# A change to a kernel

A Trainium2 kernel in raw Bass. Each change is traced through the code before it is run; then its result is given, and at the end why.

## The inputs

From the reference program:

~~~python
kernel_name = 'mk_adaln_ffn_d4_seqx_r8_ae2f1e'
~~~

The reference program's inputs, by name, type and shape:

~~~text
x: float32 [128, 32, 512]
cond_128: float32 [128, 128]
fside_S_0: float32 [32]
L0_cond_W0: float32 [128, 128]
L0_cond_b0: float32 [128]
L0_cond_W1: float32 [128, 128]
L0_cond_b1: float32 [128]
L0_cond_W2: float32 [128, 8]
L0_cond_b2: float32 [8]
L0_cond_weight: float32 [8, 32, 32, 1]
L0_cond_bias_k: float32 [8, 32]
L0_ffn_W_base: float32 [512, 512]
L0_ffn_b_base: float32 [512]
L0_ffn_W_gate: float32 [8, 512]
L0_ffn_A: float32 [8, 16, 512]
L0_ffn_B: float32 [8, 512, 16]
L1_cond_weight: float32 [32, 8, 9]
L1_cond_c_weight: float32 [32, 128]
L1_ffn_W_base: float32 [512, 512]
L1_ffn_b_base: float32 [512]
L1_ffn_W_router: float32 [8, 512]
L1_ffn_A_stack: float32 [8, 16, 512]
L1_ffn_B_stack: float32 [8, 512, 16]
L2_cond_W0: float32 [128, 128]
L2_cond_b0: float32 [128]
L2_cond_W1: float32 [128, 128]
L2_cond_b1: float32 [128]
L2_cond_W2: float32 [128, 8]
L2_cond_b2: float32 [8]
L2_cond_weight: float32 [8, 32, 32, 1]
L2_cond_bias_k: float32 [8, 32]
L2_ffn_rmsnorm_weight: float32 [512]
L2_ffn_Wg: float32 [1376, 512]
L2_ffn_Wu: float32 [1376, 512]
L2_ffn_Wd: float32 [512, 1376]
L3_cond_W0: float32 [128, 128]
L3_cond_b0: float32 [128]
L3_cond_W1: float32 [128, 128]
L3_cond_b1: float32 [128]
L3_cond_W2: float32 [128, 8]
L3_cond_b2: float32 [8]
L3_cond_weight: float32 [8, 32, 32, 1]
L3_cond_bias_k: float32 [8, 32]
L3_ffn_base_W: float32 [512, 512]
L3_ffn_base_b: float32 [512]
L3_ffn_router_W: float32 [15, 512]
L3_ffn_router_b: float32 [15]
L3_ffn_A: float32 [8, 16, 512]
L3_ffn_B: float32 [8, 512, 16]
L3_ffn_expert_map: int32 [15]
~~~

## The kernel

This version passes the check below. Parts that the changes do not touch are left out, as marked.

~~~python
import concourse.bass as bass
from concourse import mybir
from contextlib import ExitStack
P = 128
SAMPLES, CH, H = 128, 32, 512
ROWS = SAMPLES * CH
TILES = ROWS // P
SPT = P // CH
KH = H // P
EXPERTS, RANK = 8, 16
ER = EXPERTS * RANK
ROUTED = 15
INNER = 1376
ICH = 344
# ... lines 15 to 17 left out
PH = 4
NJ = H // PH
# ... lines 20 to 24 left out
NW = {l: H + ER + PADLOG[l] for l in (0, 1, 3)}
SCALING = {0: 1.0, 1: 2.0, 3: 2.0}
MLPS = (0, 2, 3)
MLPW = 2 * P + EXPERTS + 2
AGG = CH * CH
FIRST_LOOP, LAST_LOOP = 6, 30
STEPS = TILES + 4
GUK = (2 * INNER + P - 1) // P
GU_LAST = 2 * INNER - (GUK - 1) * P
UNITS = GUK + KH
GROUPS = GUK // 2 + KH
QSETS, QPARTS = 4, 3
WSLOTS = 3
# ... lines 38 to 47 stand in the diff
        self.at = base + off if isinstance(base, int) else self.value(1, 0)
    def value(self, mult, add):
        key = (mult, mult * self.off + add)
        if key in self.known:
            return self.known[key]
        return self.base * mult + key[1]
    def back(self, n):
        return Tile(self.base, self.off - n, self.known)
    def live(self):
        return not isinstance(self.at, int) or 0 <= self.at < TILES
def after(eng, sem, tile, per=1, step=None):
    if isinstance(tile.at, int):
        assert tile.at < TILES
        if tile.at < 0:
            return
    eng.wait_ge(sem, tile.value(per, per if step is None else step))
def landed(eng, sems, tile):
    if isinstance(tile.at, int) and tile.at < 0:
        return
    eng.wait_ge(sems[tile.par], tile.value(8, 16 - 8 * tile.par))
def after_last(eng, *uses):
    for sem, tile in uses:
        if tile.live():
            return after(eng, sem, tile)
def at(ap, tile, n=1):
    return ap[bass.ds(tile.value(n, 0), n)]
def build(nc, d):
# ... lines 75 to 78 left out
    with ctx:
        def sb(name, shape, dt=fp32):
            return ctx.enter_context(nc.sbuf_tensor(name, shape, dt))
        def sem(name):
            return ctx.enter_context(nc.semaphore(name))
        agg_dram = {l: nc.dram_tensor(f"agg{l}", (TILES, P, CH), fp32, kind="Internal").ap() for l in MLPS}
        aggb_dram = {l: nc.dram_tensor(f"aggb{l}", (TILES, P), fp32, kind="Internal").ap() for l in MLPS}
        scales_dram = nc.dram_tensor("scales", (1, (GUK + KH) * P), fp32, kind="Internal").ap()
        w_hi = {l: sb(f"w{l}_hi", [P, KH, NW[l]], fp32r) for l in (0, 1, 3)}
        w_lo = {l: sb(f"w{l}_lo", [P, KH, NW[l]], fp32r) for l in (0, 1, 3)}
# ... lines 89 to 91 left out
        wgu = sb("wgu", [P, KH, 2 * INNER], bf16)
# ... lines 93 to 98 left out
        cond_bias = sb("cond_bias", [P, 3, TILES])
        ident = sb("ident", [P, P])
# ... lines 101 to 107 left out
        xs_hi = {l: sb(f"xs{l}_hi", [P, H], fp32r) for l in MLPS}
        xs_lo = {l: sb(f"xs{l}_lo", [P, H], fp32r) for l in MLPS}
        aw = {l: [sb(f"aw{l}_{b}", [P, CH]) for b in range(2)] for l in MLPS}
        bd = sb("bd", [P, SPT, CH])
        bd_hi = {l: sb(f"bd{l}_hi", [P, P], fp32r) for l in MLPS}
        bd_lo = {l: sb(f"bd{l}_lo", [P, P], fp32r) for l in MLPS}
        cset_hi = [sb(f"c_hi_{b}", [P, KH, P], fp32r) for b in range(2)]
# ... lines 115 to 123 left out
        q_t = sb("q_t", [P, KH, P], bf16)
# ... lines 125 to 144 left out
        bias_col = {l: [sb(f"bias_col{l}_{b}", [P, 1]) for b in range(2)] for l in MLPS}
# ... lines 146 to 170 left out
        bias_rows = part(3 * P, TILES).rearrange("p (m n) -> p m n", m=3)
        assert taken[0] <= KH * INNER
# ... lines 173 to 179 left out
        down_am = sb("down_am", [P, KH, QPARTS])
        wscale_t = sb("wscale_t", [UNITS, P])
        bank = {n: ctx.enter_context(nc.psum_tensor(n, [P, H], fp32))
                for n in ("X1", "X2", "X3", "G", "U", "HB", "YA", "YB")}
        ybank = {0: bank["YA"], 1: bank["YB"], 3: bank["YA"]}
        hb = bank["HB"]
        HT = 256
        in_mlp, in_cond, in_ctx, in_mix, in_rows, in_map, in_c2 = (
            sem(n) for n in ("in_mlp", "in_cond", "in_ctx", "in_mix", "in_rows", "in_map", "in_c2"))
        in_w = [sem(f"in_w{b}") for b in range(WSLOTS)]
        in_q = [sem(f"in_q{b}") for b in range(QSETS)]
        in_scales = sem("in_scales")
        agg_out = [sem(f"agg_out{l}") for l in MLPS]
        scales_out, scales_mm, scales_ok = sem("scales_out"), sem("scales_mm"), sem("scales_ok")
        in_x0 = [sem(f"in_x0_{b}") for b in range(2)]
        in_aw = {l: [sem(f"in_aw{l}_{b}") for b in range(2)] for l in MLPS}
        out_stored = [sem(f"out_stored{b}") for b in range(2)]
        pool_const, ident_ok, blocks_ok, iota_ok, member_ok, pads_ok = (
            sem(n) for n in ("pool_const", "ident_ok", "blocks_ok", "iota_ok", "member_ok", "pads_ok"))
        net_mm, net_act, att_dve, mix_mm, ctx_mm, ctx_ok, c2_mm, c2_ok = (
            sem(n) for n in ("net_mm", "net_act", "att_dve", "mix_mm", "ctx_mm", "ctx_ok", "c2_mm", "c2_ok"))
        mix_ev = [sem(f"mix_ev{l}") for l in MLPS]
        w_hi_ok, w_lo_ok = sem("w_hi_ok"), sem("w_lo_ok")
        q_am, q_all, q_s, q_max, q_mm, q_ev = (sem(n) for n in ("q_am", "q_all", "q_s", "q_max", "q_mm", "q_ev"))
        q_scaled = [sem(n) for n in ("q_scaled_act", "q_scaled_dve")]
        hi_ok, lo_ok, bd_full, bd_hi_ok, bd_lo_ok, cond_mm = (
            {l: sem(f"{n}{l}") for l in MLPS} for n in ("xs_hi", "xs_lo", "bd_full", "bd_hi", "bd_lo", "cond_mm"))
        cf_ok, ct_mm = ({l: sem(f"{n}{l}") for l in (0, 3)} for n in ("cf_ok", "ct_mm"))
        col_ok = {l: sem(f"col_ok{l}") for l in MLPS}
        c_hi_ok, c_lo_ok, hl_mm, y_done, rt, exp_ok, hw_ok, hwt_mm, hwt_hi_ok, hwt_lo_ok, y_mm, xb_ok, x_ok = (
            {l: sem(f"{n}{l}") for l in (0, 1, 3)} for n in (
                "c_hi", "c_lo", "hl_mm", "y_done", "rt", "exp_ok", "hw_ok", "hwt_mm", "hwt_hi", "hwt_lo", "y_mm",
                "xb_ok", "x_ok"))
        t1_mm, xt_ok, t1b_mm, xp_hi_ok, xp_lo_ok, cv_mm, cz_ok, t1c_mm = (
            sem(n) for n in ("t1_mm", "xt_ok", "t1b_mm", "xp_hi", "xp_lo", "cv_mm", "cz_ok", "t1c_mm"))
        cw_ok, sq_ok, st, rms_ok, tq_mm, qt_ok = (sem(n) for n in ("cw_ok", "sq_ok", "st", "rms_ok", "tq_mm", "qt_ok"))
        am_done, rq = (sem(n) for n in ("am_done", "rq"))
        g_mm, u_mm, g_ok, silu_ok, u_ok, h_ok, am_ok = (
            sem(n) for n in ("g_mm", "u_mm", "g_ok", "silu", "u_ok", "h_ok", "am_ok"))
        st2, r2_ok, tq2_mm, q2t_ok, dn_mm, x3s_ok, x3_ok = (
            sem(n) for n in ("st2", "r2_ok", "tq2_mm", "q2t_ok", "dn_mm", "x3s_ok", "x3_ok"))
        pieces = []
        for l in (0, 1, 3):
            if l == 1:
                pieces.append((d["conv_w"].rearrange("p a n -> p (a n)"),
                               conv_hi[:, :, :].rearrange("p a n -> p (a n)"),
                               conv_lo[:, :, :].rearrange("p a n -> p (a n)"), 3 * P))
# ... lines 227 to 233 stand in the diff
                out = []
                for a in range(2):
                    u = 2 * g + a
# ... lines 237 to 242 left out
        def part_target(g, a):
# ... lines 244 to 246 left out
            return wd[:, a * KH:a * KH + cols // P, (u - GUK) * P:(u - GUK + 1) * P]
# ... lines 248 to 250 left out
        for g in range(GROUPS):
            parts_before.append(parts_before[-1] + len(parts_of(g)))
            act_before.append(act_before[-1] + scaled_by_act(g))
            loads.append(16 * sum(len(parts_of(h)) for h in range(g % QSETS, g + 1, QSETS)))
        QBANKS = ("G", "U", "X3")
        MIXBANKS = (("G", "U"), ("X1", "X2"), ("HB", "X3"))
# ... lines 257 to 262 left out
        def _(sp):
            sp.dma_start(mlp[:, :, :], d["mlp"]).then_inc(in_mlp, 16)
            sp.dma_start(cond_t[:, :], d["cond_t"]).then_inc(in_cond, 16)
            sp.dma_start(b2row[:, :, :].rearrange("p a b -> p (a b)"),
                         d["b2"].broadcast_to((P, 3 * EXPERTS))).then_inc(in_mlp, 16)
            for n in range(6):
                sp.dma_start(mix[n], d["mix"][:, n // 2, (n % 2) * H:(n % 2 + 1) * H]).then_inc(in_mix, 16)
            sp.dma_start(mixb[:, :, :], d["mix"][:, :, AGG:AGG + CH]).then_inc(in_mix, 16)
            sp.dma_start(ctx_w, d["ctx_w"]).then_inc(in_ctx, 16)
            sp.dma_start(ctx_b[:, :], d["ctx_b"]).then_inc(in_ctx, 16)
            def piece(n):
                src, _, _, w = pieces[n]
                if n >= WSLOTS:
                    sp.wait_ge(w_hi_ok, n - WSLOTS + 1)
                    sp.wait_ge(w_lo_ok, n - WSLOTS + 1)
                sp.dma_start(wslot[n % WSLOTS][:, 0:w], src).then_inc(in_w[n % WSLOTS], 16)
            sp.dma_start(map_i[:, :], d["expert_map"].broadcast_to((P, ROUTED))).then_inc(in_map, 16)
            for n in range(WSLOTS):
                piece(n)
            sp.dma_start(x0[0][:, :], d["x"][0:P]).then_inc(in_x0[0], 16)
            for r, (name, dst) in enumerate((("bias0", bias[0]), ("bias1", bias[1]), ("bias3", bias[3]),
# ... lines 284 to 298 stand in the diff
                k = MLPS.index(l)
                sp.wait_ge(agg_out[k], 48)
                after(sp, bd_full[l], t.back(2))
                sp.dma_start(aw[l][t.par][:, :], at(agg_dram[l], t).rearrange("t p o -> (t p) o")).then_inc(
                    in_aw[l][t.par], 16)
            def load_next(t):
                if t.live() and not (isinstance(t.at, int) and t.at == 0):
                    after(sp, x_ok[0], t.back(2))
                    sp.dma_start(x0[t.par][:, :], at(d["x"], t, P)).then_inc(in_x0[t.par], 16)
# ... lines 308 to 310 left out
            def store(t):
                if not t.live():
                    return
                after(sp, x_ok[3], t)
                sp.dma_start(at(d["out"], t, P), x3[t.par]).then_inc(out_stored[t.par], 16)
            def step(base, off, known=None):
                i = Tile(base, off, known)
                load_next(i.back(-1))
                store(i.back(4))
            def group(g):
                if g < QSETS:
                    for m in range(3):
                        sp.wait_ge(agg_out[m], 48)
                else:
# ... lines 325 to 350 stand in the diff
            sp.wait_ge(q_mm, parts_before[GROUPS])
            sp.dma_start(wgu_s[:, :], scales_dram[:, 0:2 * INNER].broadcast_to((P, 2 * INNER))).then_inc(in_scales, 16)
            sp.dma_start(wd_s[:, :], scales_dram[:, GUK * P:].broadcast_to((P, H))).then_inc(in_scales, 16)
            for i in range(3, FIRST_LOOP):
                step(i - i % 2, i % 2)
            with sp.Fori(FIRST_LOOP, LAST_LOOP, 2) as i:
                known = {(1, c): sp.snap(i + c) for c in range(-5, 3)}
                known |= {(P, c * P): sp.snap(i * P + c * P) for c in (-4, -3, 1, 2)}
                step(i, 0, known)
                step(i, 1, known)
            for i in range(LAST_LOOP, STEPS):
                step(i - i % 2, i % 2)
            for b in range(2):
                sp.wait_ge(out_stored[b], 16 * (TILES // 2))
        @block.gpsimd
        def _(pool):
            g = nc.gpsimd
            g.memset(ident[:, :], 0.0).then_inc(pool_const, 1)
# ... lines 369 to 372 left out
            g.affine_select(out=ident[:, :], in_=ident[:, :], compare_op=ALU.not_equal, fill=1.0, base=0,
                            pattern=[[-1, P]], channel_multiplier=1).then_inc(ident_ok, 1)
            g.affine_select(out=blocks[:, :, :], in_=blocks[:, :, :], compare_op=ALU.is_ge, fill=0.0, base=0,
                            pattern=[[-CH, SPT], [0, CH]], channel_multiplier=1).then_inc(pool_const, 1)
            pool.wait_ge(pool_const, 3)
            g.affine_select(out=blocks[:, :, :], in_=blocks[:, :, :], compare_op=ALU.is_ge, fill=0.0, base=CH - 1,
# ... lines 379 to 406 left out
            def x0_low(t):
                if not t.live():
                    return
                landed(pool, in_x0, t)
                low(0, t, x0[t.par][:, :], (xs_hi[0][:, :], hi_ok[0]), (xs_lo[0][:, :], lo_ok[0]))
# ... lines 412 to 426 left out
            def step(base, off):
                i = Tile(base, off)
                t1, t2, t3, t4 = (i.back(n) for n in (1, 2, 3, 4))
                gated(3, t3)
                add_bias(0, i, x0[i.par][:, :], (hi_ok[0], lo_ok[0]))
                add_bias(3, t4, x3[t4.par], (hi_ok[3], lo_ok[3]))
                kernels(0, i.back(-1))
                kernels(3, t4.back(-1))
                add_bias(1, t1, x1[t1.par][:, :], (t1_mm,))
                if t2.live():
                    after(pool, st, t2, 6, 1)
                    g.tensor_tensor(rms[:, :], ms[:, :], neg_half[:, :], ALU.pow).then_inc(rms_ok, 1)
                if t3.live():
                    after(pool, x3s_ok, t3)
                    g.tensor_tensor(x3[t3.par], x3[t3.par], x2[t3.par][:, :], ALU.add).then_inc(x3_ok, 1)
                    after(pool, x3_ok, t3)
                    low(3, t3, x3[t3.par], (xs_hi[3][:, :], hi_ok[3]), (xs_lo[3][:, :], lo_ok[3]))
                kernels(2, t2.back(-1))
                x0_low(i.back(-1))
                gated(0, t2)
# ... lines 447 to 454 stand in the diff
                step(i - i % 2, i % 2)
            with pool.Fori(FIRST_LOOP, LAST_LOOP, 2) as i:
                step(i, 0)
                step(i, 1)
            for i in range(LAST_LOOP, STEPS):
                step(i - i % 2, i % 2)
        @block.scalar
        def _(act):
            s = nc.scalar
            def split_hi(n):
                _, hi, _, w = pieces[n]
                act.wait_ge(in_w[n % WSLOTS], 16 * (n // WSLOTS + 1))
                s.activation(hi, wslot[n % WSLOTS][:, 0:w], ACT.Copy).then_inc(w_hi_ok, 1)
            act.wait_ge(in_mlp, 32)
# ... lines 469 to 479 left out
            for n in range(2):
                split_hi(n)
            for m in range(3):
                act.wait_ge(mix_mm, 3 * m + 1)
                s.activation(mixed[m][0], bank[MIXBANKS[m][0]][:, :], ACT.Copy).then_inc(mix_ev[m], 1)
            act.wait_ge(ctx_mm, 1)
            act.wait_ge(in_ctx, 32)
            s.activation(conv_bias[:, :], bank["YA"][:, 0:P], ACT.Identity, bias=ctx_b[:, :]).then_inc(ctx_ok, 1)
            for n in range(2, piece_end[0]):
                split_hi(n)
# ... lines 490 to 495 left out
            def cond_out(l, t):
# ... lines 497 to 499 left out
                after(act, col_ok[l], t)
                s.activation(c_full[l], bank["X2" if l == 0 else "X3"][:, :], ACT.Identity,
                             bias=bias_col[l][t.par][:, :]).then_inc(cf_ok[l], 1)
            def c_high(l, t):
# ... lines 504 to 510 left out
                s.activation(c_hi[l][:, :, :].rearrange("p a b -> p (a b)"), bank["X2" if l == 0 else "X3"][:, :],
# ... lines 512 to 532 left out
                v = gu[:, c % 2, 0, :]
                s.activation(v, v, ACT.Silu, scale=s1[t.par][:, :]).then_inc(silu_ok, 1)
            def step(base, off):
# ... lines 536 to 545 stand in the diff
                    for k in range(3):
                        v = hh[:, 4 * P * k:min(4 * P * (k + 1), INNER)]
                        s.activation(v, v, ACT.Identity, scale=s2inv[:, :], bias=MAGIC).then_inc(r2_ok, 1)
                if t2.live():
                    after(act, x_ok[1], t2)
# ... lines 551 to 557 stand in the diff
                    src = bank["GUG"[k]]
                    n = 4 if k < 2 else 2
                    out = q2_t[:, 4 * k:4 * k + n, :].rearrange("p a b -> p (a b)")
# ... lines 561 to 564 left out
                c_high(3, t4)
                if t1.live():
                    after(act, t1_mm, t1)
                    after(act, t1b_mm, t1.back(1))
# ... lines 569 to 574 left out
                if t1.live():
                    after(act, t1b_mm, t1)
                    after(act, cv_mm, t1.back(1))
# ... lines 578 to 591 stand in the diff
                    after(act, cond_mm[3], t3.back(1))
                    s.activation(xs_hi[3][:, :], x3[t3.par], ACT.Copy).then_inc(hi_ok[3], 1)
                if t2.live():
# ... lines 595 to 599 left out
                hwt_high(3, t4)
                if t1.live():
                    after(act, t1c_mm, t1)
                    after_last(act, (y_done[0], i), (y_done[1], t1.back(1)))
# ... lines 604 to 613 stand in the diff
                for a, (_, rows, cols, _, u) in enumerate(parts_of(g)):
                    n = parts_before[g] + a
                    act.wait_ge(q_mm, n + 1)
# ... lines 617 to 624 left out
            def quantise(n):
                if n >= 3:
                    evacuate(n - 3)
                if n == GROUPS + 1:
                    evacuate(n - 2)
                g = n - 1
                if 0 <= g < GROUPS:
                    act.wait_ge(q_max, g + 1)
                    for slot, rows, cols, _, u in parts_of(g)[0:scaled_by_act(g)]:
                        s.activation(slot[:, 0:cols], slot[:, 0:cols], ACT.Identity, scale=winv[:, u:u + 1],
# ... lines 635 to 645 stand in the diff
                step(i, 0)
                step(i, 1)
            for i in range(LAST_LOOP, STEPS):
                step(i - i % 2, i % 2)
        @block.vector
        def _(dve):
            v = nc.vector
            def split_lo(n):
                _, hi, lo, w = pieces[n]
                dve.wait_ge(w_hi_ok, n + 1)
                v.tensor_tensor(lo, wslot[n % WSLOTS][:, 0:w], hi.bitcast(fp32), ALU.subtract).then_inc(w_lo_ok, 1)
# ... lines 657 to 662 left out
            dve.wait_ge(in_map, 16)
# ... lines 664 to 667 left out
            dve.wait_ge(in_mlp, 32)
            dve.wait_ge(net_mm, 9)
            lgs = bank["X3"][:, 0:3 * EXPERTS].rearrange("p (m e) -> p m e", m=3)
# ... lines 671 to 684 left out
            for n in range(2):
                split_lo(n)
            for m in range(3):
                dve.wait_ge(mix_mm, 3 * m + 2)
# ... lines 689 to 699 stand in the diff
                after(dve, sq_ok if l == 2 else cf_ok[l], t.back(2))
                v.tensor_copy(bias_col[l][t.par][:, :],
                              cond_bias[:, MLPS.index(l), bass.ds(t.at, 1)]).then_inc(col_ok[l], 1)
            def c_low(l, t):
# ... lines 704 to 706 left out
                v.tensor_tensor(c_lo[l][:, :, :].rearrange("p a b -> p (a b)"), bank["X2" if l == 0 else "X3"][:, :],
# ... lines 708 to 805 left out
            def step(base, off):
                i = Tile(base, off)
                t1, t2, t3, t4 = (i.back(n) for n in (1, 2, 3, 4))
                largest(3, t3)
                if t3.live():
# ... lines 811 to 814 left out
                                    ALU.max).then_inc(st2, 1)
                    after(dve, st2, t3, 4, 2)
                    v.reciprocal(s2r[:, :], s2[t3.par][:, :]).then_inc(st2, 1)
# ... lines 818 to 832 stand in the diff
                    v.tensor_tensor(xs_lo[2][:, :], x2[t2.par][:, :], xs_hi[2][:, :].bitcast(fp32),
# ... lines 834 to 840 stand in the diff
                    after(dve, tq_mm, t2.back(1))
                    v.scalar_tensor_tensor(cw[:, :], bank["X1"][:, :], bias_col[2][t2.par][:, :], rmsw[:, :],
                                           ALU.add, ALU.mult).then_inc(cw_ok, 1)
# ... lines 844 to 849 left out
                if t1.live():
                    after(dve, xp_hi_ok, t1)
# ... lines 852 to 866 left out
                if t3.live():
                    after(dve, dn_mm, t3)
                    landed(dve, out_stored, t3.back(2))
# ... lines 870 to 876 stand in the diff
                    after(dve, t1c_mm, t1.back(1))
                    v.tensor_tensor(cz[:, :].rearrange("p (s j) -> p s j", s=SPT),
                                    bank["X2"][:, :].rearrange("p (s j) -> p s j", s=SPT),
                                    conv_bias[:, bass.ds(t1.at * SPT, SPT)][:, :, None].broadcast_to((P, SPT, NJ)),
                                    ALU.add).then_inc(cz_ok, 1)
                bias_column(0, i.back(-1))
                bias_column(3, t4.back(-1))
                if isinstance(t2.at, int) and t2.at == 0:
                    dve.wait_ge(in_scales, 32)
                gate_up(0, t2)
                hwt_low(3, t4)
                if t1.live():
                    after(dve, c_hi_ok[1], t1)
                    v.tensor_tensor(c_lo[1][:, :, :].rearrange("p r (s c) -> p s r c", s=SPT),
# ... lines 891 to 902 stand in the diff
                largest(2, t2)
                gate_up(3, t2)
            def quantise(g):
                if g == GROUPS:
                    dve.wait_ge(scales_mm, 1)
                    v.tensor_copy(wscale_t[:, :], bank["X1"][0:UNITS, 0:P]).then_inc(scales_ok, 1)
                if g >= GROUPS:
                    return
                parts = parts_of(g)
                down = g >= GUK // 2
                dve.wait_ge(in_q[g % QSETS], loads[g])
                dve.wait_ge(q_am, 1)
                for a, (slot, rows, cols, _, u) in enumerate(parts):
                    am_out = down_am[:, u - GUK, a:a + 1] if down else wam[0:rows, u:u + 1]
                    v.tensor_reduce(am_out, slot[0:rows, 0:cols], axis=AX.X, op=ALU.max,
                                    apply_absolute_value=True).then_inc(q_am, 1)
                dve.wait_ge(q_am, 1 + parts_before[g + 1])
                u, n = parts[0][4], 1 if down else 2
                if down:
                    v.tensor_reduce(wam[:, u:u + 1], down_am[:, u - GUK, :], axis=AX.X, op=ALU.max).then_inc(q_all, 1)
                    dve.wait_ge(q_all, u - GUK + 1)
                v.tensor_scalar(wscale[:, u:u + n], wam[:, u:u + n], 1.0 / QMAX, 1e-8, ALU.mult,
                                ALU.max).then_inc(q_s, 1)
                dve.wait_ge(q_s, g + 1)
                v.reciprocal(winv[:, u:u + n], wscale[:, u:u + n]).then_inc(q_max, 1)
                dve.wait_ge(q_max, g + 1)
# ... lines 929 to 942 stand in the diff
                step(i, 0)
                step(i, 1)
            for i in range(LAST_LOOP, STEPS):
                step(i - i % 2, i % 2)
        @block.tensor
        def _(pe):
            mm = nc.tensor.matmul
            tr = nc.tensor.transpose
            pe.wait_ge(in_mlp, 32)
            pe.wait_ge(in_cond, 16)
# ... lines 953 to 955 left out
            pe.wait_ge(in_ctx, 32)
# ... lines 957 to 961 left out
            for m in range(3):
                pe.wait_ge(net_act, m + 4)
                mm(bank["X3"][:, m * EXPERTS:(m + 1) * EXPERTS], h2[:, m * P:(m + 1) * P],
                   mlp[:, m, 2 * P:2 * P + EXPERTS], start=True, stop=True).then_inc(net_mm, 1)
            pe.wait_ge(ident_ok, 1)
            for m in range(3):
                pe.wait_ge(att_dve, 7 + m)
                tr(bank["HB"][0:8, m * P:(m + 1) * P], att[:, m, :], ident[:, :]).then_inc(net_mm, 1)
            pe.wait_ge(in_mix, 16 * 7)
            for m in range(3):
# ... lines 972 to 974 left out
                       stop=True).then_inc(mix_mm, 1)
                if m:
# ... lines 977 to 991 stand in the diff
                for s in (hi_ok[l], lo_ok[l], bd_hi_ok[l], bd_lo_ok[l]):
                    after(pe, s, t)
# ... lines 994 to 996 left out
            def turn_cond(l, t, b):
# ... lines 998 to 1000 left out
                for k in range(KH):
                    last = tr(bank[b][:, k * P:(k + 1) * P], c_full[l][:, k * P:(k + 1) * P], ident[:, :])
                last.then_inc(ct_mm[l], 1)
            def hidden_logits(l, t, free):
# ... lines 1005 to 1009 left out
                for k in range(KH):
                    last = mm3(hb[:, 0:NW[l] - H], c_hi[l][:, k, :], c_lo[l][:, k, :], w_hi[l][:, k, H:],
                               w_lo[l][:, k, H:], k == 0, k == KH - 1)
                last.then_inc(hl_mm[l], 1)
            def base(l, t, free, ks=range(KH)):
# ... lines 1015 to 1018 left out
                for k in ks:
                    last = mm3(ybank[l][:, :], c_hi[l][:, k, :], c_lo[l][:, k, :], w_hi[l][:, k, 0:H],
                               w_lo[l][:, k, 0:H], k == 0, False)
                if ks[-1] == KH - 1:
                    last.then_inc(y_done[l], 1)
            def hidden_t(l, t):
# ... lines 1025 to 1027 left out
                tr(hb[:, HT:HT + P], hw[:, :], ident[:, :]).then_inc(hwt_mm[l], 1)
# ... lines 1029 to 1035 left out
            def turn_product(t, k):
# ... lines 1037 to 1042 left out
                for c in range(4 * k, min(4 * k + 4, IK)):
                    w = P if c < IK - 1 else ILAST
                    last = tr(dst[0:w, (c % 4) * P:(c % 4 + 1) * P], hh[:, c * P:c * P + w], ident[:, :])
                last.then_inc(tq2_mm, 1)
            def gate_up(c, t):
# ... lines 1048 to 1050 left out
                for w, b, ok, done in ((0, "G", g_ok, g_mm), (1, "U", u_ok, u_mm)):
# ... lines 1052 to 1055 left out
                    for k in range(KH):
                        at = w * INNER + c * ICH
                        last = mm(bank[b][:, 0:ICH], q_t[:, k, :], wgu[:, k, at:at + ICH], start=(k == 0),
                                  stop=(k == KH - 1))
                    last.then_inc(done, 1)
            def step(base_, off):
                i = Tile(base_, off)
# ... lines 1063 to 1076 stand in the diff
                turn_product(t3, 1)
                if t1.live():
                    after(pe, x_ok[0], t1)
                    after_last(pe, (c_lo_ok[0], i), (cz_ok, t2))
                    rows = x1[t1.par][:, :].rearrange("p (j q) -> p q j", q=PH)
                    for q in range(PH):
                        last = tr(bank["X2"][:, q * P:(q + 1) * P], rows[:, q, :], ident[:, :])
                    last.then_inc(t1_mm, 1)
                base(0, i, [(x_ok[3], i.back(5)), (x_ok[0], i.back(1))])
                turn_product(t3, 2)
                if t1.live():
                    after(pe, xt_ok, t1)
                    for s in range(SPT):
                        last = tr(bank["X2"][:, s * NJ:(s + 1) * NJ],
                                  xt[:, s, :, :].rearrange("p q c -> p (q c)"), ident[:, :])
                    last.then_inc(t1b_mm, 1)
                hidden_t(0, i)
                fill(i, 4, quantise)
                cond(2, t2, "X1", [(c_lo_ok[1], t2)])
                if t3.live():
                    after(pe, q2t_ok, t3, 4)
                    after_last(pe, (c_lo_ok[3], t4), (x3s_ok, t3.back(1)))
                    for c in range(IK):
                        w = P if c < IK - 1 else ILAST
                        last = mm(bank["X3"][:, :], q2_t[0:w, c, :], wd[0:w, c, :], start=(c == 0),
                                  stop=(c == IK - 1))
# ... lines 1103 to 1112 stand in the diff
                                   xp_lo[:, :, n:n + NJ], n == 0, n == 2)
                    last.then_inc(cv_mm, 1)
                if t2.live():
                    after(pe, rq, t2)
                    for k in range(KH):
                        last = tr(bank["X1"][:, k * P:(k + 1) * P], cw[:, k * P:(k + 1) * P], ident[:, :])
                    last.then_inc(tq_mm, 1)
                base(3, t4, [(x_ok[0], i), (x_ok[3], t4.back(1))], front)
                if isinstance(t2.at, int) and t2.at == 0:
                    pe.wait_ge(q_ev, parts_before[GROUPS])
                gate_up(0, t2)
                hidden_t(3, t4)
                if t1.live():
                    after(pe, cz_ok, t1)
                    after_last(pe, (qt_ok, t2), (c_lo_ok[1], t2))
                    for s in range(SPT):
                        last = tr(bank["X1"][:, s * P:(s + 1) * P], cz[:, s * NJ:(s + 1) * NJ], ident[:, :])
                    last.then_inc(t1c_mm, 1)
                fill(i, 6, quantise)
# ... lines 1132 to 1137 stand in the diff
                base(1, t1, [(x_ok[1], t2)], front)
                gate_up(3, t2)
            def quantise(g):
                if g == GROUPS:
                    pe.wait_ge(q_max, GROUPS)
                    pe.wait_ge(c_lo_ok[1], 1)
                    tr(bank["X1"][0:UNITS, 0:P], wscale[:, :], ident[:, :]).then_inc(scales_mm, 1)
                g -= 2
                if g < 0:
                    return
                for a, (slot, rows, cols, _, _) in enumerate(parts_of(g)):
                    by_act = a < scaled_by_act(g)
                    if by_act:
                        pe.wait_ge(q_scaled[0], act_before[g] + a + 1)
                    else:
                        pe.wait_ge(q_scaled[1], g + 1)
                    n = parts_before[g] + a
                    if n >= 3:
                        pe.wait_ge(q_ev, n - 2)
                    for k in range(0, cols, P):
                        w = min(P, cols - k)
                        last = tr(bank[QBANKS[n % 3]][0:w, k:k + rows], slot[0:rows, k:k + w], ident[0:rows, 0:rows])
# ... lines 1160 to 1175 stand in the diff
                step(i, 1)
            for i in range(LAST_LOOP, STEPS):
                step(i - i % 2, i % 2)
def kernel(**inputs):
# ... lines 1180 to 1185 left out
    def chunks(m):
        return m.reshape(KH, P, -1).transpose(1, 0, 2)
    w0 = np.concatenate([a["L0_ffn_W_base"], a["L0_ffn_A"].reshape(ER, H), a["L0_ffn_W_gate"]]).T
    w1 = np.concatenate([a["L1_ffn_W_base"], a["L1_ffn_A_stack"].reshape(ER, H), a["L1_ffn_W_router"]]).T
    w3 = np.concatenate([a["L3_ffn_base_W"], a["L3_ffn_A"].reshape(ER, H), a["L3_ffn_router_W"],
                         np.zeros((1, H), np.float32)]).T
    conv = np.zeros((3, PH, CH, PH, CH), np.float32)
    w = a["L1_cond_weight"]
    per = w.shape[1]
    for n in range(3):
        for q in range(PH):
            for r in range(PH):
                tap = PH * (n - 1) + q - r + TAPS // 2
                if 0 <= tap < TAPS:
                    for o in range(CH):
                        g = o // per
                        conv[n, q, g * per:(g + 1) * per, r, o] = w[o, :, tap]
    mlp = np.stack([np.concatenate([a[f"L{l}_cond_W0"], a[f"L{l}_cond_W1"], a[f"L{l}_cond_W2"],
                                    a[f"L{l}_cond_b0"][:, None], a[f"L{l}_cond_b1"][:, None]], axis=1)
                    for l in MLPS], axis=1)
    mix = np.stack([np.concatenate([a[f"L{l}_cond_weight"][..., 0].transpose(0, 2, 1).reshape(EXPERTS, AGG),
                                    a[f"L{l}_cond_bias_k"]], axis=1) for l in MLPS], axis=1)
    arrays = {
# ... lines 1209 to 1211 left out
        "b2": np.concatenate([a[f"L{l}_cond_b2"] for l in MLPS])[None],
# ... lines 1213 to 1215 left out
        "conv_w": conv.reshape(3, P, P).transpose(1, 0, 2),
        "w0": chunks(w0),
        "w1": w1.reshape(NJ, PH, -1),
# ... lines 1219 to 1241 left out
~~~

## The check

Each version is built for the chip and then run in the instruction-level simulator with its race detector on. The run must end, and the outputs must be finite and agree with the reference within bounds. A version can fail by a data race, a semaphore race, a deadlock, NaN or inf, wrong values, a read of memory that it has not written, or a refusal by the build. The simulator fills memory that was never written with NaN and refuses most reads of bytes that still belong to an earlier tile.

## Change 1, to the kernel above

~~~diff
--- before.py
+++ after.py
@@ -38,10 +38,14 @@
 FILLS = {0: 5, 1: 7, 2: 5}
 FIRST_FILL = {0: 0, 1: 5, 2: 12}
 assert GROUPS == 15
+PIECES0, PIECES = KH + 1, 3 * (KH + 1) + 1
 RT, RT3 = 10, 11
-def fill(i, place, quantise):
+def fill(i, place, quantise, split=None):
     if isinstance(i.at, int) and place <= FILLS.get(i.at, 0):
-        quantise(FIRST_FILL[i.at] + place - 1)
+        n = FIRST_FILL[i.at] + place - 1
+        quantise(n)
+        if split and PIECES0 + n < PIECES:
+            split(PIECES0 + n)
 class Tile:
     def __init__(self, base, off, known=None):
         self.base, self.off, self.par, self.known = base, off, off % 2, known or {}
@@ -227,7 +231,8 @@
             for k in range(KH):
                 pieces.append((d[f"w{l}"][:, k, :], w_hi[l][:, k, :], w_lo[l][:, k, :], NW[l]))
             pieces.append((d[f"b{l}"], b_hi[l][:, :], b_lo[l][:, :], H))
-        piece_end = {0: 5, 1: 11, 3: 16}
+        piece_end = {0: PIECES0, "conv": PIECES0 + 1, "w1": 2 * PIECES0, 1: 2 * PIECES0 + 1, 3: PIECES}
+        assert len(pieces) == PIECES
         def parts_of(g):
             slots = qslots[g % QSETS * QPARTS:]
             if g < GUK // 2:
@@ -284,15 +289,18 @@
                                              ("rmsw", rmsw))):
                 sp.dma_start(dst[:, :], d[name].broadcast_to((P, H))).then_inc(in_rows, 16)
             sp.dma_start(router_b[:, :], d["router_b"].broadcast_to((P, ROUTED))).then_inc(in_rows, 16)
-            for m, l in enumerate(MLPS):
+            for n in range(WSLOTS, piece_end[0]):
+                piece(n)
+            def mixed_out(m, l):
                 sp.wait_ge(mix_ev[m], 3)
                 for h in range(2):
                     sp.dma_start(agg_dram[l].rearrange("t (s i) o -> (t s) (i o)", s=SPT)[:, h * H:(h + 1) * H],
                                  mixed[m][h]).then_inc(agg_out[m], 16)
                 sp.dma_start(aggb_dram[l].rearrange("t (s o) -> (t s) o", s=SPT),
                              aggb_sb[:, m, :]).then_inc(agg_out[m], 16)
-            for n in range(WSLOTS, piece_end[0]):
-                piece(n)
+            def bias_back(m, l):
+                sp.wait_ge(agg_out[m], 48)
+                sp.dma_start(bias_rows[:, m, :], aggb_dram[l]).then_inc(in_c2, 16)
             def params(l, t):
                 if not t.live():
                     return
@@ -325,26 +333,25 @@
                     sp.wait_ge(q_mm, parts_before[g - QSETS + 1])
                 for slot, rows, cols, src, _ in parts_of(g):
                     sp.dma_start(slot[0:rows, 0:cols], src).then_inc(in_q[g % QSETS], 16)
-            for m, l in enumerate(MLPS):
-                sp.wait_ge(agg_out[m], 48)
-                sp.dma_start(bias_rows[:, m, :], aggb_dram[l]).then_inc(in_c2, 16)
+            mixed_out(0, 0)
+            mixed_out(1, 2)
+            bias_back(0, 0)
             load_next(Tile(0, 0))
+            mixed_out(2, 3)
+            bias_back(1, 2)
+            bias_back(2, 3)
             for g in range(QSETS):
                 group(g)
-            step(0, 0)
-            for n in range(piece_end[0], piece_end[0] + WSLOTS):
-                piece(n)
-            for g in range(QSETS, QSETS + 3):
-                group(g)
-            for n in range(piece_end[0] + WSLOTS, piece_end[1]):
-                piece(n)
-            step(0, 1)
-            for g in range(QSETS + 3, GROUPS - 1):
-                group(g)
-            for n in range(piece_end[1], piece_end[3]):
-                piece(n)
-            group(GROUPS - 1)
-            step(2, 0)
+            for i in range(3):
+                step(i - i % 2, i % 2)
+                if i == 0:
+                    for n in range(PIECES0, PIECES0 + WSLOTS):
+                        piece(n)
+                for n in range(FIRST_FILL[i], FIRST_FILL[i] + FILLS[i]):
+                    if QSETS <= n - 2 + QSETS < GROUPS:
+                        group(n - 2 + QSETS)
+                    if PIECES0 + n + WSLOTS < PIECES:
+                        piece(PIECES0 + n + WSLOTS)
             sp.wait_ge(scales_ok, 1)
             sp.dma_start(scales_dram.rearrange("a (c p) -> (a c) p", p=P), wscale_t[:, :]).then_inc(scales_out, 16)
             sp.wait_ge(scales_out, 16)
@@ -447,8 +454,8 @@
                 gated(1, t2)
                 gated(2, t2)
             pool.wait_ge(in_rows, 16 * 5)
+            x0_low(Tile(0, 0))
             kernels(0, Tile(0, 0))
-            x0_low(Tile(0, 0))
             step(0, 0)
             step(0, 1)
             for i in range(2, FIRST_LOOP):
@@ -536,10 +543,10 @@
                 i = Tile(base, off)
                 t1, t2, t3, t4 = (i.back(n) for n in (1, 2, 3, 4))
                 cond_out(0, i)
-                fill(i, 1, quantise)
+                fill(i, 1, quantise, split_hi)
                 hwt_high(1, t2)
                 c_high(0, i)
-                fill(i, 2, quantise)
+                fill(i, 2, quantise, split_hi)
                 cond_out(3, t4)
                 if t3.live():
                     after(act, st2, t3, 4)
@@ -551,7 +558,7 @@
                     after(act, cond_mm[2], t2.back(1))
                     s.activation(xs_hi[2][:, :], x2[t2.par][:, :], ACT.Copy).then_inc(hi_ok[2], 1)
                 exps(0, i)
-                fill(i, 3, quantise)
+                fill(i, 3, quantise, split_hi)
                 def product_out(k):
                     after(act, tq2_mm, t3, 3, k + 1)
                     after(act, dn_mm, t3.back(1))
@@ -578,14 +585,14 @@
                     s.activation(xp_hi[:, :, 1:1 + NJ], bank["X2"][:, :].rearrange("p (s j) -> p s j", s=SPT),
                                  ACT.Copy).then_inc(xp_hi_ok, 1)
                 hwt_high(0, i)
-                fill(i, 4, quantise)
+                fill(i, 4, quantise, split_hi)
                 if t2.live():
                     after(act, cw_ok, t2)
                     after(act, u_mm, t2.back(1), NCH)
                     s.activation(q_t[:, :, :].rearrange("p a b -> p (a b)"), bank["X1"][:, :], ACT.Square,
                                  bias=bias_col[2][t2.par][:, :], accum_out=ss[:, :]).then_inc(sq_ok, 1)
                 x0_high(i.back(-1))
-                fill(i, 5, quantise)
+                fill(i, 5, quantise, split_hi)
                 exps(3, t4)
                 if t3.live():
                     after(act, x3_ok, t3)
@@ -604,10 +611,10 @@
                     s.activation(c_hi[1][:, :, :].rearrange("p r (s c) -> p s r c", s=SPT),
                                  bank["X1"][:, :].rearrange("p (s r c) -> p s r c", s=SPT, r=PH),
                                  ACT.Copy).then_inc(c_hi_ok[1], 1)
-                fill(i, 6, quantise)
+                fill(i, 6, quantise, split_hi)
                 silu(1, t2)
                 exps(1, t1)
-                fill(i, 7, quantise)
+                fill(i, 7, quantise, split_hi)
                 silu(2, t2)
                 silu(3, t2)
             def evacuate(g):
@@ -635,11 +642,7 @@
                                      bias=MAGIC).then_inc(q_scaled[0], 1)
             x0_high(Tile(0, 0))
             step(0, 0)
-            for n in range(piece_end[0], piece_end[1]):
-                split_hi(n)
             step(0, 1)
-            for n in range(piece_end[1], piece_end[3]):
-                split_hi(n)
             for i in range(2, FIRST_LOOP):
                 step(i - i % 2, i % 2)
             with act.Fori(FIRST_LOOP, LAST_LOOP, 2) as i:
@@ -689,11 +692,14 @@
                 v.tensor_copy(mixed[m][1], bank[MIXBANKS[m][1]][:, :]).then_inc(mix_ev[m], 1)
                 dve.wait_ge(mix_mm, 3 * m + 3)
                 v.tensor_copy(aggb_sb[:, m, :], bank["YB"][:, m * P:m * P + CH]).then_inc(mix_ev[m], 1)
-            for n in range(2, piece_end[0]):
-                split_lo(n)
-            dve.wait_ge(c2_mm, 1)
-            v.tensor_copy(cond_bias[:, :, :].rearrange("p m t -> p (m t)"),
-                          bank["X3"][:, P:P + 3 * TILES]).then_inc(c2_ok, 1)
+            for m in range(3):
+                dve.wait_ge(c2_mm, m + 1)
+                v.tensor_copy(cond_bias[:, m, :], bank["X3"][:, P + m * TILES:P + (m + 1) * TILES]).then_inc(c2_ok, 1)
+                if m == 0:
+                    dve.wait_ge(c2_ok, 1)
+                    v.tensor_copy(bias_col[0][0][:, :], cond_bias[:, 0, 0:1]).then_inc(col_ok[0], 1)
+                    for n in range(2, piece_end[0]):
+                        split_lo(n)
             def bias_column(l, t):
                 if not t.live():
                     return
@@ -818,15 +824,15 @@
                     after(dve, st2, t3, 4, 3)
                     after(dve, r2_ok, t3.back(1), 3)
                     v.tensor_tensor(s2inv[:, :], s2r[:, :], s1[t3.par][:, :], ALU.mult).then_inc(st2, 1)
-                fill(i, 1, quantise)
+                fill(i, 1, quantise, split_lo)
                 hwt_low(1, t2)
                 c_low(0, i)
-                fill(i, 2, quantise)
+                fill(i, 2, quantise, split_lo)
                 residual(1, t2, x1[t2.par][:, :], x2[t2.par][:, :], [(x3_ok, t2.back(2))])
                 bias_column(2, t2)
                 router01_pick(0, i)
                 router01_weigh(0, i)
-                fill(i, 3, quantise)
+                fill(i, 3, quantise, split_lo)
                 if t2.live():
                     after(dve, hi_ok[2], t2)
                     after(dve, cond_mm[2], t2.back(1))
@@ -834,7 +840,7 @@
                                     ALU.subtract).then_inc(lo_ok[2], 1)
                 c_low(3, t4)
                 hwt_low(0, i)
-                fill(i, 4, quantise)
+                fill(i, 4, quantise, split_lo)
                 if t2.live():
                     after(dve, cond_mm[2], t2)
                     after(dve, col_ok[2], t2)
@@ -870,7 +876,7 @@
                     v.scalar_tensor_tensor(x3[t3.par], bank["X3"][:, :], s2[t3.par][:, :], wd_s[:, :], ALU.mult,
                                            ALU.mult).then_inc(x3s_ok, 1)
                 residual(0, i, x0[i.par][:, :], x1[i.par][:, :], [(x_ok[1], i.back(2))])
-                fill(i, 5, quantise)
+                fill(i, 5, quantise, split_lo)
                 router3(t4)
                 if t1.live():
                     after(dve, cv_mm, t1)
@@ -891,12 +897,12 @@
                                     bank["X1"][:, :].rearrange("p (s r c) -> p s r c", s=SPT, r=PH),
                                     c_hi[1][:, :, :].rearrange("p r (s c) -> p s r c", s=SPT).bitcast(fp32),
                                     ALU.subtract).then_inc(c_lo_ok[1], 1)
-                fill(i, 6, quantise)
+                fill(i, 6, quantise, split_lo)
                 largest(0, t2)
                 gate_up(1, t2)
                 residual(3, t4, x3[t4.par], x3[t4.par], [])
                 router01_pick(1, t1)
-                fill(i, 7, quantise)
+                fill(i, 7, quantise, split_lo)
                 largest(1, t2)
                 gate_up(2, t2)
                 router01_weigh(1, t1)
@@ -929,14 +935,9 @@
                 for slot, rows, cols, _, u in parts[scaled_by_act(g):]:
                     x = slot[0:rows, 0:cols]
                     v.tensor_scalar(x, x, winv[0:rows, u:u + 1], MAGIC, ALU.mult, ALU.add).then_inc(q_scaled[1], 1)
-            dve.wait_ge(c2_ok, 1)
-            bias_column(0, Tile(0, 0))
+            dve.wait_ge(c2_ok, 3)
             step(0, 0)
-            for n in range(piece_end[0], piece_end[1]):
-                split_lo(n)
             step(0, 1)
-            for n in range(piece_end[1], piece_end[3]):
-                split_lo(n)
             for i in range(2, FIRST_LOOP):
                 step(i - i % 2, i % 2)
             with dve.Fori(FIRST_LOOP, LAST_LOOP, 2) as i:
@@ -977,15 +978,17 @@
                     pe.wait_ge(mix_ev[m - 1], 3)
                 mm(bank["YB"][:, m * P:m * P + CH], att_t[:, m, :], mixb[:, m, :], start=True,
                    stop=True).then_inc(mix_mm, 1)
-            pe.wait_ge(in_c2, 48)
-            for m in range(3):
-                last = tr(bank["X3"][:, P + m * TILES:P + (m + 1) * TILES], bias_rows[:, m, :],
-                          ident[0:TILES, 0:TILES])
-            last.then_inc(c2_mm, 1)
-            pe.wait_ge(c2_ok, 1)
-            def split_done(n):
-                pe.wait_ge(w_hi_ok, n)
-                pe.wait_ge(w_lo_ok, n)
+            def turn_bias(m):
+                pe.wait_ge(in_c2, 16 * (m + 1))
+                if m:
+                    pe.wait_ge(c2_ok, m)
+                tr(bank["X3"][:, P + m * TILES:P + (m + 1) * TILES], bias_rows[:, m, :],
+                   ident[0:TILES, 0:TILES]).then_inc(c2_mm, 1)
+            turn_bias(0)
+            def weights_split(t, first, which):
+                if isinstance(t.at, int) and t.at == first:
+                    pe.wait_ge(w_hi_ok, piece_end[which])
+                    pe.wait_ge(w_lo_ok, piece_end[which])
             def cond(l, t, b, free):
                 if not t.live():
                     return
@@ -1063,14 +1066,19 @@
                 t1, t2, t3, t4 = (i.back(n) for n in (1, 2, 3, 4))
                 front, rear = range(0, KH // 2), range(KH // 2, KH)
                 cond(0, i, "X2", [(cz_ok, t2), (c_lo_ok[0], i.back(1))])
+                if isinstance(i.at, int) and i.at == 0:
+                    turn_bias(1)
+                    turn_bias(2)
                 fill(i, 1, quantise)
                 base(1, t2, [], rear)
                 hidden_t(1, t2)
                 turn_cond(0, i, "X2")
                 fill(i, 2, quantise)
                 cond(3, t4, "X3", [(x3s_ok, t4)])
+                weights_split(t2, 0, 1)
                 lora(1, t2)
                 turn_cond(3, t4, "X3")
+                weights_split(i, 0, 0)
                 hidden_logits(0, i, [(hwt_lo_ok[1], t2), (hwt_lo_ok[0], i.back(1))])
                 fill(i, 3, quantise)
                 turn_product(t3, 0)
@@ -1103,10 +1111,12 @@
                     last.then_inc(dn_mm, 1)
                 lora(0, i)
                 fill(i, 5, quantise)
+                weights_split(t4, 0, 3)
                 hidden_logits(3, t4, [(hwt_lo_ok[0], i), (hwt_lo_ok[1], t2), (hwt_lo_ok[3], t4.back(1))])
                 if t1.live():
                     after(pe, xp_hi_ok, t1)
                     after(pe, xp_lo_ok, t1)
+                    weights_split(t1, 0, "conv")
                     out = bank["X2"][:, :].rearrange("p (s j) -> p s j", s=SPT)
                     for n in range(3):
                         last = mm3(out, conv_hi[:, n, :], conv_lo[:, n, :], xp_hi[:, :, n:n + NJ],
@@ -1132,6 +1142,7 @@
                 base(3, t4, [], rear)
                 gate_up(1, t2)
                 lora(3, t4)
+                weights_split(t1, 0, "w1")
                 hidden_logits(1, t1, [(hwt_lo_ok[3], t4), (hwt_lo_ok[0], i), (hwt_lo_ok[1], t2)])
                 fill(i, 7, quantise)
                 gate_up(2, t2)
@@ -1160,16 +1171,9 @@
                     last.then_inc(q_mm, 1)
                 if g == GROUPS - 2:
                     pe.wait_ge(scales_ok, 1)
-            split_done(piece_end[0])
             pe.wait_ge(ctx_ok, 1)
-            step(0, 0)
-            split_done(piece_end[1])
             pe.wait_ge(pads_ok, 4)
-            step(0, 1)
-            for i in range(2, 4):
-                step(0 + i - i % 2, i % 2)
-            split_done(piece_end[3])
-            for i in range(4, FIRST_LOOP):
+            for i in range(0, FIRST_LOOP):
                 step(i - i % 2, i % 2)
             with pe.Fori(FIRST_LOOP, LAST_LOOP, 2) as i:
                 step(i, 0)
~~~

### Trace

1. The diff, hunk by hunk.
 - Constants: PIECES0 = 5, PIECES = 16. `fill` gains `split`, called with piece 5+n.
 - `piece_end` becomes {0: 5, "conv": 6, "w1": 10, 1: 11, 3: 16}.
 - SP: pieces 3 and 4 move ahead of the mix stores. `mixed_out` and `bias_back` are interleaved. Steps 0 to 2 interleave groups and pieces (`in_q`, `in_w`, `in_c2`, `agg_out`).
 - Pool: `x0_low` and `kernels` for tile 0 swap.
 - ACT: the fills gain `split_hi`, and its loops go.
 - DVE: three `cond_bias` copies replace one (bank X3, `c2_mm`, `c2_ok`), `bias_col[0][0]` is written directly, and the fills gain `split_lo`.
 - PE: `turn_bias(0)` stands before the steps, and 1 and 2 inside step 0. `weights_split` replaces `split_done`.

2. Piece counts. FILLS 5, 7, 5 with FIRST_FILL 0, 5, 12 give n = 0..4, 5..11, 12..16. Splits run while 5+n < 16, so n = 0..10 covers pieces 5..15 once each, and `len(pieces)` is 15 + 1 = 16. On SP, pieces 5, 6 and 7 follow step 0, then 5+n+3 for n = 0..7 gives 8..15. Every piece is loaded once, in order. ACT and DVE split in the same order, and each `in_w` slot wait 16*(n//3+1) has its earlier loads gated by `w_hi_ok` and `w_lo_ok`. This closes.

3. Groups. `group(n+2)` for 4 <= n+2+... resolves as follows: the condition `QSETS <= n - 2 + QSETS < GROUPS` is n >= 2 and n <= 12, giving groups 4..14. Groups 0..3 were issued before. Group 4 waits `q_mm` for group 0, which PE turns at quantise(2). Piece 8 at n = 0 needs the split of piece 5, at fill n = 0. Piece 10 at n = 2 follows group 4 and needs piece 7 split at n = 2, before which nothing needs piece 10. No cycle shows here.

4. Weight waits. `weights_split(t1, 0, "conv")` runs in step 1 after fill place 5 (n = 9), and piece 5 is split at n = 0. "w1" needs 10 pieces; piece 9 is split at n = 4, in step 0. Key 1 needs 11; piece 10 is split at n = 5 in step 1, and its reader `lora(1, t2)` with t2 = 0 is in step 2. Key 3 needs 16; piece 15 is at n = 10 in step 1, and the wait stands in step 4. `weights_split(i, 0, 0)` precedes `hidden_logits(0, 0)`. Readers stay covered.

5. Tile 0 column. DVE waits `c2_ok` 1 before reading `cond_bias[:, 0, 0:1]`, then increments `col_ok[0]`. The later `bias_column` for tile 0 of layer 0 is removed, so the count stays 1. `dve.wait_ge(c2_ok, 3)` comes after the DVE's own three copies. The second and third need `turn_bias(1)` and `(2)`, which PE issues after `cond(0, 0)`. That cond needs the Pool and ACT preparation of x0 and the block kernels. ACT's `x0_high` follows its first five splits, and DVE does `split_lo` 2..4 between the m = 0 and m = 1 copies, so ACT and SP advance. No cycle is visible, though the end of `cond` is left out.

6. The bias return semaphore. Before, PE waited `in_c2` 48, the total of three DMAs. Now `turn_bias(0)` waits 16, with `pe.wait_ge(in_c2, 16 * (m + 1))`. Can increments of another DMA meet it? SP's order is `mixed_out(0,0)`, `mixed_out(1,2)`, `bias_back(0,0)`, `load_next(Tile(0,0))` (no `x0` load, since at is 0), `mixed_out(2,3)`, `bias_back(1,2)`, `bias_back(2,3)`. Between the first and second `in_c2` DMAs SP waits `mix_ev[2]` 3 and `agg_out[1]` 48. Neither waits for the first return.

7. Does another engine supply that order? `mix_ev[2]` comes from ACT and DVE after `mix_mm` 7, 8 and 9, and PE issues all of those before `turn_bias(0)`. `agg_out[1]` counts only the stores of m = 1. SP has no wait on `in_c2` or `c2_mm`. So the return of m = 1 can be in flight while PE waits for 16, and so can that of m = 2. "DMA: Bandwidth & Descriptors" in the Trainium skill says one issuing queue does not complete FIFO, and that two DMAs sharing a semaphore can fill an early wait with the later one's engine increments. The value 16 may be, say, 10 from m = 0 and 6 from m = 1, while `bias_rows[:, 0, :]` is only partly landed. The `turn_bias(1)` wait for 32 has the same fault against m = 2. The suspicion stands.

8. Bank X3. MIXBANKS[2] is ("HB", "X3"), so DVE reads all of X3 into `mixed[2][1]` after `mix_mm` 8. The transpose of `turn_bias(0)` writes X3 columns 128 up. PE has waited only `mix_ev[0]` and `mix_ev[1]`. The old 48 carried `mix_ev[2]` through SP's mixed stores; the new 16 comes from a DMA issued before `mixed_out(2,3)`. `ctx_ok` stands after this and is an ACT signal anyway. The DVE read is therefore unordered with the PE write, a second fault, reached only behind the wait of step 7. In time, the DVE copy probably finishes under the two DMA latencies.

9. X3 in later turns: `turn_bias(1)` waits `c2_ok` 1 and `turn_bias(2)` waits 2, so PE writes alternate with DVE copies. `cond(0, 0)` uses X2, whose mixed read is covered by `mix_ev[1]`. These close.

10. Pool swap: `x0_low` needs `in_x0` and ACT's `x0_high`, and its outputs keep their semaphores. ACT reaches `x0_high` without needing Pool's tile 0 kernels in the printed lines. No fault shows.

11. Weighing: the piece and group schedules hold. Two faults remain around `turn_bias(0)`. The partial wait on `in_c2` is met first, on every schedule, since nothing orders the later returns behind it; the unordered X3 write follows that wait. The forecast is a semaphore race, with a data race on X3 as the nearest alternative.

Verdict before the run: it fails with a semaphore race (chance of passing: 5 in 100).

### Result

The version failed with a data race.

~~~text
PsumBankConflict: PSUM bank conflict (core 0): PE WRITE(X3) and the earlier DVE READ(X3) both use PSUM bank 2, partitions 0-31, and nothing orders them: the earlier instruction is DVE instruction #25 and engine PE is only synchronized with DVE instructions through #24.
Prior Instruction I-1994 : DVE TensorCopy wait:S[mix_mm]>=8 out=[dt.float32@x2_0_set:[[512, 128], [1, 512]]] in=[dt.float32@X3_set:[[512, 128], [1, 512]]]  update:S[mix_ev3]++1
Current Instruction I-4038 :  PE Matmult wait:S[in_c2]>=16 out=[dt.float32@X3_set+128:[[512, 128], [1, 32]]] in=[dt.float32@ident_set:[[128, 32], [1, 32]], dt.float32@wgu_set+4510:[[5504, 32], [1, 128]]] start_tensor_calc=True stop_tensor_calc=True is_transpose=True tile_size=(32, 128) tile_position=(0, 0)  update:S[c2_mm]++1
~~~

## Trying a fix

Step 8 found this: PE's Matmult behind `in_c2` 16 is `turn_bias(0)`, and DVE instruction #25 is the X3 copy raising `mix_ev3`. PE needs `mix_ev[2]` at 3. Step 7's shared `in_c2` also needs each earlier return landed before SP issues the next.

~~~diff
--- before.py
+++ after.py
@@ -300,4 +300,6 @@
                              aggb_sb[:, m, :]).then_inc(agg_out[m], 16)
             def bias_back(m, l):
+                if m:
+                    sp.wait_ge(in_c2, 16 * m)
                 sp.wait_ge(agg_out[m], 48)
                 sp.dma_start(bias_rows[:, m, :], aggb_dram[l]).then_inc(in_c2, 16)
@@ -985,4 +987,5 @@
                 tr(bank["X3"][:, P + m * TILES:P + (m + 1) * TILES], bias_rows[:, m, :],
                    ident[0:TILES, 0:TILES]).then_inc(c2_mm, 1)
+            pe.wait_ge(mix_ev[2], 3)
             turn_bias(0)
             def weights_split(t, first, which):
~~~

All three `mix_ev[2]` increments follow `mix_mm` 7 to 9, already issued by PE, so the new wait closes X3 without a cycle. SP waits 16 and 32 only on returns already issued, which makes PE's partial counts exact. Later X3 turns in `quantise` follow DVE's `c2_ok` 3 through `q_max`. The remaining risk is a hidden fault in left-out preparation of `cond(0, 0)` or the reordered start. Chance of passing: 85 in 100.

The patched version passed the check.

The pass shows that with both patched hunks the check finds no missing order; the version was not run on a chip. `pe.wait_ge(mix_ev[2], 3)` cures the X3 fault. The wait in `bias_back` makes PE's partial counts exact, but neither hunk was tested alone, and no run reported that hazard. Given up is the overlap of the three bias returns, and SP's later loads stand behind those waits too. The try says that the shared `in_c2` needs each earlier return landed before the next is issued; that is one cure, and one semaphore per return would be another that keeps the overlap, which was not run. The printed lines show no further place to mend.

## Why change 1 failed

The deciding rule is in the message and in the Trainium skill's "PSUM — Partial Sum Buffer": two engines in one bank and quadrant must be ordered. Before the change, all three mixed stores waited for their `mix_ev[m]` before any return was issued, and PE waited for 48, so the old total ordered PE behind DVE's copy.

On a chip an overlap raises `PSUM_COLLISION` and can spoil the read. The columns overlap too, so a late copy would pick up bias values. Whether timing makes them meet is not run.

The trace in hindsight. Step 8 found the reported pair. Step 11 then ranked it below the `in_c2` wait, calling that "on every schedule". Nothing checked this: a premature 16 needs increments from `bias_back(1, 2)`, which SP issues only after `mixed_out(2, 3)`, so it depends on timing. The X3 pair is unordered even when 16 comes wholly from the first DMA. Step 8's remark that the copy "probably finishes" first supplies no order.

The shared-semaphore hazard of step 7 is supported by the DMA page, but no run reported it. The patched version lacks it: SP issues each later return only after `in_c2` has reached the full count of the earlier ones, so every later increment is ordered after the increments that PE's wait counts.

Step 9 closed X3 without following the third `cond_bias` copy to the next X3 write. The printed quantise path orders it: DVE passes `dve.wait_ge(c2_ok, 3)` before any `q_max` increment, which precedes every `q_scaled` that PE awaits.

To carry over. When one full-count wait is split into partial waits so that the first use starts earlier, list every other engine's reads and writes of the memory and PSUM banks concerned that the old total ordered through other queues, and check that each is still ordered. Check also that no increment outside the partial count can fill it early. Where both faults stand at one wait, mend both: a report of one does not clear the other.
